# A change to a kernel

A Trainium2 kernel in Tile. Each change is traced through the code before it is run; then its result is given, and at the end why.

## The inputs

From the reference program:

~~~python
kernel_name = 'mk_seq_preln_d1_jaxref_r4_9ed6d1'
_drawn_inputs = setup_inputs
def setup_inputs(seed: int=0):
    np.random.seed(seed)
    _w = jnp.asarray
    def _L0_attn_setup():
        import jax, jax.numpy as jnp
        import numpy as np
        DIM = 256
        HEADS = 16
        DIM_HEAD = 64
        DIM_INNER = HEADS * DIM_HEAD
        def rms_norm(x, gamma):
            eps = 1e-12
            norm = jnp.maximum(jnp.linalg.norm(x, axis=-1, keepdims=True), eps)
            return x / norm * x.shape[-1] ** 0.5 * (gamma + 1.0)
        key = jax.random.key(seed)
        k1, k2, k3 = jax.random.split(key, 3)
        x = jax.random.normal(k1, (2, 512, DIM), dtype=jnp.float32)
        gamma = jnp.zeros((DIM,), dtype=jnp.float32)
        w_qkv = jax.random.normal(k2, (DIM, DIM_INNER * 3), dtype=jnp.float32) * DIM ** (-0.5)
        w_out = jax.random.normal(k3, (DIM_INNER, DIM), dtype=jnp.float32) * DIM_INNER ** (-0.5)
        return {'x': x, 'gamma': gamma, 'w_qkv': w_qkv, 'w_out': w_out}
    _L0_attn_in = _L0_attn_setup()
    def _L0_ffn_setup():
        import jax, jax.numpy as jnp
        import numpy as np
        NUM_EXPERTS = 8
        TOP_K = 2
        key = jax.random.key(seed)
        ks = jax.random.split(key, 4)
        B, S, H, F = (4, 1024, 256, 1024)
        x = jax.random.normal(ks[0], (B, S, H), dtype=jnp.float32)
        router_w = jax.random.normal(ks[1], (H, NUM_EXPERTS), dtype=jnp.float32) * 0.02
        w1 = jax.random.normal(ks[2], (H, F), dtype=jnp.float32) * 0.02
        b1 = jnp.zeros((F,), dtype=jnp.float32)
        w2 = jax.random.normal(ks[3], (F, H), dtype=jnp.float32) * 0.02
        b2 = jnp.zeros((H,), dtype=jnp.float32)
        return {'x': x, 'router_w': router_w, 'w1': w1, 'b1': b1, 'w2': w2, 'b2': b2}
    _L0_ffn_in = _L0_ffn_setup()
    _d = {'L0_attn_x': _L0_attn_in['x'], 'L0_attn_gamma': _L0_attn_in['gamma'], 'L0_attn_w_qkv': _L0_attn_in['w_qkv'], 'L0_attn_w_out': _L0_attn_in['w_out'], 'L0_ffn_router_w': _L0_ffn_in['router_w'], 'L0_ffn_w1': _L0_ffn_in['w1'], 'L0_ffn_b1': _L0_ffn_in['b1'], 'L0_ffn_w2': _L0_ffn_in['w2'], 'L0_ffn_b2': _L0_ffn_in['b2']}
    _x0 = _d['L0_attn_x']
    _d['L0_attn_x'] = jax.random.normal(jax.random.fold_in(jax.random.key(seed), 1), (8, 512, 256), dtype=_x0.dtype)
    del _x0
    return _d
def setup_inputs(seed=0):
    import zlib
    import numpy as np
    out = dict(_drawn_inputs(seed))
    spreads = {'L0_attn_gamma': (0.0, 0.416), 'L0_ffn_b1': (0.0, 0.1), 'L0_ffn_b2': (0.0, 0.1)}
    factors = {'L0_ffn_router_w': 8.0}
    for name, (base, spread) in spreads.items():
        noise = np.random.default_rng([zlib.crc32(name.encode()), seed]).standard_normal(out[name].shape)
        drawn = base * np.exp(spread * noise) if base else spread * noise
        out[name] = jnp.asarray(drawn.astype(out[name].dtype))
    for name, factor in factors.items():
        out[name] = (out[name] * factor).astype(out[name].dtype)
    return out
~~~

## The kernel

This version passes the check below. Parts that the changes do not touch are left out, as marked.

~~~python
from contextlib import ExitStack
from math import log
import concourse.bass as bass
import concourse.tile as tile
from concourse import mybir
from concourse.bass import ts
from concourse.masks import make_identity
from concourse._compat import with_exitstack
F32 = mybir.dt.float32
F32R = mybir.dt.float32r
F16 = mybir.dt.float16
U32 = mybir.dt.uint32
AF = mybir.ActivationFunctionType
ALU = mybir.AluOpType
AX = mybir.AxisListType
PSUM = bass.MemoryType.PSUM
DRAM = bass.MemoryType.DRAM
HEADS = 16
DH = 64
LN_EPS = 1e-5
NORM_EPS = 1e-12
P = 128
KEEP = False
PIN = 127
FREE = 1
RING = 4
SHIFT = 10
VW = 130
class Ordered:
    def __init__(self, tc, engine, on=False):
        self.tc, self.engine, self.on, self.last = tc, engine, on, None
    def __getattr__(self, name):
        method = getattr(self.engine, name)
        def issue(*args, **kw):
            i = method(*args, **kw)
            if self.on:
                if self.last is not None:
                    self.tc.add_manual_dep(
                        i.ins, self.last.name,
                        mybir.DependencyInfo(
                            mybir.DependencyClass.NoSync, mybir.DependencyReason.DATA
# ... lines 42 to 48 left out
    def __init__(self, tc):
        nc = tc.nc
        self.tensor = Ordered(tc, nc.tensor, True)
        self.vector, self.scalar = Ordered(tc, nc.vector), Ordered(tc, nc.scalar)
        self.gpsimd, self.sync = Ordered(tc, nc.gpsimd), Ordered(tc, nc.sync)
    def keep_order(self, on):
        for e in (self.vector, self.scalar, self.gpsimd, self.sync):
            e.on = on
# ... lines 57 to 70 left out
):
    nc = Core(tc)
    nc.keep_order(True)
    B, S, D = x.shape
    INNER = HEADS * DH
    NE = router_w.shape[1]
    NF = w1.shape[1] // P
    NT = S // P
    NC = D // P
    NP = HEADS // 2
    NTA = B * NT
    const = ctx.enter_context(tc.tile_pool(name="const", bufs=1))
    stat = ctx.enter_context(tc.tile_pool(name="stat", bufs=1))
    tiny = ctx.enter_context(tc.tile_pool(name="tiny", bufs=3))
    stage = ctx.enter_context(tc.tile_pool(name="stage", bufs=6))
    dram = ctx.enter_context(tc.tile_pool(name="dram", bufs=1, space=DRAM))
# ... lines 87 to 89 left out
    def load_x(b, queues=(nc.sync,)):
        xs[b] = const.tile([P, NT, D], F32, tag="x", name=f"x{b}", bufs=2)
        for i, q in enumerate(queues):
            rows = ts(i, NT // len(queues))
            q.dma_start(out=xs[b][:, rows, :], in_=xr[b][:, rows, :])
    def staged(name, src, eng, shape=(NC, 512)):
        t = stage.tile([P, *shape], F32, tag="stage", name=name)
        eng.dma_start(out=t, in_=src)
        return t
    wqkv_r = w_qkv.rearrange("(c p) f -> p c f", p=P)
    load_x(0, (nc.sync, nc.scalar))
    gam = const.tile([P, NC], F32, name="gam")
    nc.sync.dma_start(out=gam, in_=gamma.rearrange("(c p) -> p c", p=P))
    raw = {}
    for name, off, eng in (
        ("q0", 0, nc.scalar), ("k0", INNER, nc.sync), ("v0", 2 * INNER, nc.sync),
        ("v1", 2 * INNER + 512, nc.sync), ("q1", 512, nc.sync), ("k1", INNER + 512, nc.sync),
    ):
        raw[name] = staged(f"w_{name}", wqkv_r[:, :, off : off + 512], eng)
    load_x(1)
    w_r = const.tile([P, NC, NE], F32, name="w_r")
    nc.sync.dma_start(out=w_r, in_=router_w.rearrange("(c p) e -> p c e", p=P))
    b_1 = const.tile([P, NF], F32, name="b_1")
    nc.sync.dma_start(out=b_1, in_=b1.rearrange("(c p) -> p c", p=P))
    b_2 = const.tile([P, D], F32, name="b_2")
    nc.sync.dma_start(out=b_2, in_=b2.partition_broadcast(P))
    ident = const.tile([P, P], F32, name="ident")
    make_identity(tc.nc, ident)
    halves = const.tile([P, 2, NT], F32, name="halves")
    nc.vector.memset(halves[:, 0, :], -0.5)
    nc.vector.memset(halves[:, 1, :], 0.5)
    ones = const.tile([P, P], F32R, name="ones")
    nc.vector.memset(ones.bitcast(F32), 1.0)
    gam1 = const.tile([P, NC], F32, name="gam1")
    first = const.tile([P, 1], F32, name="first")
    nc.scalar.activation(first, ones[:, 0:1].bitcast(F32), AF.Exp)
    wqk = [const.tile([P, NC, HEADS, P], F32R, tag=f"big{i}", name=f"wqk{i}") for i in range(2)]
    wr = const.tile([P, NC, 2 * NE], F32R, name="wr")
    def split(hi, lo, src, eng):
        nc.scalar.copy(hi, src)
        eng.tensor_tensor(lo, src, hi.bitcast(F32), ALU.subtract)
    def part_qk(n, half, c):
        hs, cs = slice(half * 8, half * 8 + 8), ts("qk".index(n), DH)
        src = raw[f"{n}{half}"].rearrange("p c (h e) -> p c h e", e=DH)[:, c]
        return wqk[0][:, c, hs, cs], wqk[1][:, c, hs, cs], src
    x2d = [dram.tile([P, NT, D], F32, tag=f"x2_{b}", name=f"x2_{b}") for b in range(B)]
    yTd = [dram.tile([P, NC, 2, S], F32, tag=f"yT_{b}", name=f"yT_{b}") for b in range(B)]
    comb = stat.tile([P, B, NT], F32, name="comb")
    with ExitStack() as att:
        work = att.enter_context(tc.tile_pool(name="work", bufs=1))
        e_p = att.enter_context(tc.tile_pool(name="e", bufs=4))
        hl_p = att.enter_context(tc.tile_pool(name="hl", bufs=2))
        o_p = att.enter_context(tc.tile_pool(name="o", bufs=2))
        ps_a = att.enter_context(tc.tile_pool(name="ps_a", bufs=2, space=PSUM))
        ps_s = att.enter_context(tc.tile_pool(name="ps_s", bufs=2, space=PSUM))
        ps_o = att.enter_context(tc.tile_pool(name="ps_o", bufs=1, space=PSUM))
        ps_m = att.enter_context(tc.tile_pool(name="ps_m", bufs=3, space=PSUM))
        def ring(name):
            return [work.tile([P, S], F32R, tag=f"{name}{r}", name=f"{name}{r}") for r in range(RING)]
        KK, QQ, K1, QL = ring("KK"), ring("QQ"), ring("K1"), ring("QL")
        VT = [work.tile([P, HEADS, VW], F16, tag=f"VT{r}", name=f"VT{r}") for r in range(2 * NT)]
        wv = [work.tile([P, NC, INNER], F32R, tag=f"wv{i}", name=f"wv{i}") for i in range(2)]
        wo = [work.tile([P, NP, D], F32R, tag=f"wo{i}", name=f"wo{i}") for i in range(2)]
        MX = [work.tile([P, 32], F32, tag=f"MX{r}", name=f"MX{r}") for r in range(3)]
        xnT, O, OT, po, hl = {}, {}, {}, {}, {}
        def bank(name):
            return ps_m.tile([P, S], F32, tag="pm", name=name)
        scales, wsq = {}, {}
        def square_wv(c, j):
            if j not in wsq:
                wsq[j] = stage.tile([P, NC, 512], F32R, tag="stage", name=f"wsq{j}")
            nc.scalar.activation(
                wsq[j][:, c, :], raw[f"v{j}"][:, c, :], AF.Square, scale=gam1[:, c : c + 1]
            )
        def sum_wv():
            pn = bank("pn")
            for j in range(NP):
                for c in range(NC):
                    nc.tensor.matmul(
                        pn[:, 2 * j : 2 * j + 2], wsq[j // 4][:, c, ts(j % 4, P)], ones[:, 0:2],
                        start=(c == 0 and j == 0), stop=(c == NC - 1), skip_group_check=True,
                    )
            return pn[:, 0 : 2 * NP].rearrange("p (j two) -> p j two", two=2)[:, :, 0]
        def find_scales(pn):
            v = nc.vector
            n2 = stat.tile([P, NP], F32, name="n2")
            v.tensor_scalar(n2, pn, 1e-30, 1e36, ALU.max, ALU.min)
            u = stat.tile([P, NP], U32, name="u")
            v.tensor_scalar(u, n2.bitcast(U32), 23, None, ALU.logical_shift_right)
            v.tensor_scalar(u, u, 3, None, ALU.add)
            v.tensor_scalar(u, u, 1, None, ALU.logical_shift_right)
            s = stat.tile([P, NP], U32, name="s")
            v.tensor_scalar(s, u, -1, 202, ALU.mult, ALU.add)
            si = stat.tile([P, NP], U32, name="si")
            v.tensor_scalar(si, u, 52, None, ALU.add)
            v.tensor_scalar(s, s, 23, None, ALU.logical_shift_left)
            v.tensor_scalar(si, si, 23, None, ALU.logical_shift_left)
            scales["v"], scales["o"] = s.bitcast(F32), si.bitcast(F32)
        def spread_scales(j, eng):
            dg = stage.tile([P, 4, P], F32R, tag="stage", name=f"dg{j}")
            ps = bank(f"ps{j}")
            for i in range(4):
                k = 4 * j + i
                eng.tensor_scalar(dg[:, i, :], ident, scales["v"][:, k : k + 1], None, ALU.mult)
            for i in range(4):
                nc.tensor.matmul(ps[:, ts(i, P)], ones, dg[:, i, :], start=True, stop=True)
            return ps
        def scale_wv(c, j, ps):
            rv = raw[f"v{j}"][:, c, :]
            nc.vector.tensor_tensor(rv, rv, ps, ALU.mult)
        def split_wv(c, j, eng):
            cols = ts(j, 512)
            split(wv[0][:, c, cols], wv[1][:, c, cols], raw[f"v{j}"][:, c, :], eng)
        raw_o = {}
        def load_wo(j):
            wo_r = w_out.rearrange("(c p) d -> p c d", p=P)
            raw_o[j] = staged(f"w_o{j}", wo_r[:, ts(j, 4), :], nc.sync, (4, D))
        def split_wo(k):
            t = raw_o[k // 4][:, k % 4, :]
            nc.vector.tensor_scalar(t, t, scales["o"][:, k : k + 1], None, ALU.mult)
            split(wo[0][:, k, :], wo[1][:, k, :], t, nc.vector)
        def split_wr():
            hi, lo = wr[:, :, 0:NE], wr[:, :, NE : 2 * NE]
            split(hi, lo, w_r, nc.vector)
        norm1, norm2 = {}, {}
        def new_norm(norm, b, tag):
            norm[b] = [tiny.tile([P, NT], F32, tag=f"{n}{tag}", name=n) for n in ("nm", "ssq")]
        def square(nm, ssq, xt, t):
            sq = e_p.tile([P, D], F32, tag="e", name="sq")
            c = slice(t, t + 1)
            nc.scalar.activation(sq, xt[:, t, :], AF.Square, bias=nm[:, c], accum_out=ssq[:, c])
        def sums1(b, ts_):
            if b not in norm1:
                new_norm(norm1, b, 1)
            nm = norm1[b][0][:, ts_]
            nc.vector.tensor_reduce(nm, xs[b][:, ts_, :], AX.X, ALU.add)
            nc.vector.tensor_scalar_mul(nm, nm, -1.0 / D)
        def scale1(b):
            ssq = norm1[b][1]
            t = tiny.tile([P, 2, NT], F32, tag="pow1", name="pow1")
            nc.vector.tensor_scalar(t[:, 0, :], ssq, 1.0 / D, LN_EPS, ALU.mult, ALU.add)
            nc.vector.tensor_scalar_max(t[:, 1, :], ssq, 1e-30)
            nc.gpsimd.tensor_tensor(t, t, halves, ALU.pow)
            norm1[b] += [t[:, 1, :], t[:, 0, :]]
        def scale1_length(b):
            norm, rstd = norm1[b][2:]
            nc.vector.tensor_mul(norm, norm, rstd)
        def scale1_floor(b):
            nc.vector.tensor_scalar_max(norm1[b][2], norm1[b][2], NORM_EPS)
        def scale1_invert(b):
            nc.vector.reciprocal(norm1[b][2], norm1[b][2])
        def scale1_product(b):
            norm, rstd = norm1[b][2:]
            nc.vector.scalar_tensor_tensor(norm, rstd, float(D) ** 0.5, norm, ALU.mult, ALU.mult)
        SCALE1 = (scale1, scale1_length, scale1_floor, scale1_invert, scale1_product)
        xn = {}
        def normalize(norm, b, t, tag):
            if t == 0:
                xn[tag, b] = work.tile([P, NT, D], F32, tag="xn", name=f"{tag}{b}")
            nm, _, sc = norm[b][:3]
            c = slice(t, t + 1)
            nc.vector.tensor_scalar(
                xn[tag, b][:, t, :], xs[b][:, t, :], nm[:, c], sc[:, c], ALU.add, ALU.mult
            )
        def transpose_x(b, c):
            if c == 0:
                xnT[b] = work.tile([P, NC, 2, S], F32R, tag="xnT", name=f"xnT{b}")
            pt = bank("pt")
            for t in range(NT):
                nc.tensor.transpose(pt[:, ts(t, P)], xn["x", b][:, t, ts(c, P)], ident)
            g = gam1[:, c : c + 1]
            hi, lo = xnT[b][:, c, 0, :], xnT[b][:, c, 1, :]
            return (
                lambda: nc.scalar.activation(hi, pt, AF.Copy, scale=g),
                lambda: nc.vector.scalar_tensor_tensor(
                    lo, pt, g, hi.bitcast(F32), ALU.mult, ALU.subtract
                ),
            )
        PARTS = ((0, 0), (1, 0), (0, 1))
        def make_v(b, t, j):
            pm = bank("pv")
            k = 0
            for c in range(NC):
                for i, m in PARTS:
                    nc.tensor.matmul(
                        pm, xnT[b][:, c, i, ts(t, P)], wv[m][:, c, ts(j, 512)],
                        start=(k == 0), stop=(k == 3 * NC - 1),
                    )
                    k += 1
            vt = VT[(b % 2) * NT + t][:, 8 * j : 8 * j + 8, :]
            src = pm.rearrange("p (h e) -> p h e", e=DH)
            return (
                lambda: nc.scalar.copy(vt[:, :, 0:DH], src),
                lambda: nc.vector.tensor_tensor(
                    vt[:, :, DH + 2 : VW], src, vt[:, :, 0:DH], ALU.subtract
                ),
            )
        def qkv(g):
            b, h = divmod(g, HEADS)
            pm = bank("pqk")
            k = 0
            for c in range(NC):
                for i, m in PARTS:
                    nc.tensor.matmul(
                        pm, wqk[m][:, c, h, :], xnT[b][:, c, i, :],
                        start=(k == 0), stop=(k == 3 * NC - 1),
                    )
                    k += 1
            r = g % RING
            kk, qq, k1, ql = KK[r], QQ[r], K1[r], QL[r]
            def copy(dst, src):
                nc.sync.dma_start(out=dst.bitcast(F32), in_=src.bitcast(F32))
            def high():
                nc.scalar.copy(kk, pm)
                copy(qq[0:DH, :], kk[0:DH, :])
                copy(k1[0:DH, :], kk[DH:P, :])
                copy(qq[DH:P, :], kk[0:DH, :])
            def low():
                nc.vector.tensor_tensor(ql, pm, kk.bitcast(F32), ALU.subtract)
                copy(kk[0:DH, :], ql[DH:P, :])
            return high, low
        def find_max(g, t):
            r = g % RING
            pa = ps_a.tile([P, S], F32, tag="pa", name="pa")
            nc.tensor.matmul(pa, QQ[r][0:DH, ts(t, P)], K1[r][0:DH, :], start=True, stop=True)
            mx = MX[g % len(MX)]
            return lambda: nc.vector.tensor_reduce(
                mx[:, t : t + 1], pa, AX.X, ALU.max, negate=True
            )
        def place_max(g):
            mt = tiny.tile([32, P], F32, tag="mt", name=f"mt{g}")
            for i in range(4):
                nc.vector.transpose(mt[:, ts(i, 32)], MX[g % len(MX)][ts(i, 32), :])
            nc.vector.tensor_scalar_add(mt[0:NT, :], mt[0:NT, :], SHIFT * log(2.0) * DH**0.5)
            dst = QL[g % RING][DH : DH + 1, :].bitcast(F32)
            nc.sync.dma_start(out=dst.rearrange("o (t q) -> o t q", t=NT), in_=mt[0:NT, :])
        def scores(g, c):
            r = g % RING
            ps = ps_s.tile([P, S], F32, tag="ps", name="ps")
# ... lines 329 to 332 left out
            if c == 0:
                hl[g] = [
                    hl_p.tile([P, NT, S], F16, tag=f"e{i}", name=f"e{i}_{g}") for i in range(2)
                ]
            hi, lo = hl[g][0][:, c, :], hl[g][1][:, c, :]
            e = e_p.tile([P, S], F32, tag="e", name="e")
            def exp():
                nc.scalar.activation(e, ps, AF.Exp, scale=DH**-0.5)
                nc.scalar.activation(hi, ps, AF.Exp, scale=DH**-0.5)
            return exp, lambda eng: eng.tensor_tensor(lo, e, hi, ALU.subtract)
        def weigh(g, c):
            b, h = divmod(g, HEADS)
            if c == 0:
                po[g] = ps_o.tile([P, NT, P], F32, tag="po", name=f"po{g}")
# ... lines 347 to 357 left out
        def divide(g):
            h = g % HEADS
            hl.pop(g)
            rden = tiny.tile([P, NT, 1], F32, tag="rden", name="rden")
            nc.vector.reciprocal(rden, po[g][:, :, DH : DH + 1])
            if h % 2 == 0:
                O[g // 2] = o_p.tile([P, NT, P], F32, tag="O", name=f"O{g // 2}")
            nc.vector.tensor_tensor(
                O[g // 2][:, :, ts(h % 2, DH)], po.pop(g)[:, :, 0:DH],
                rden.to_broadcast([P, NT, DH]), ALU.mult,
            )
        def transpose_o(p):
            pt = bank("pot")
            for t in range(NT):
                nc.tensor.transpose(pt[:, ts(t, P)], O[p][:, t, :], ident)
            O.pop(p)
            OT[p] = stage.tile([P, 2, S], F32R, tag="stage", name=f"OT{p}")
            hi, lo = OT[p][:, 0, :], OT[p][:, 1, :]
            return (
                lambda: nc.scalar.copy(hi, pt),
                lambda: nc.vector.tensor_tensor(lo, pt, hi.bitcast(F32), ALU.subtract),
            )
        def project(b, half, t):
            pm = bank("pp")
            k = 0
# ... lines 383 to 396 left out
            def add():
                nc.vector.scalar_tensor_tensor(
                    xt, pm[:, :D], 1.0, xt, ALU.mult, ALU.add, accum_out=nm
                )
                nc.sync.dma_start(out=x2d[b][:, t, :], in_=xt)
                nc.vector.tensor_scalar_mul(nm, nm, -1.0 / D)
            return None, add
        def square1(b, t):
            square(*norm1[b][:2], xs[b], t)
        def square2(b, t):
            square(*norm2[b][:2], xs[b], t)
        def scale2(b):
            t = tiny.tile([P, NT], F32, tag="pow2", name="pow2")
            nc.vector.tensor_scalar(t, norm2[b][1], 1.0 / D, LN_EPS, ALU.mult, ALU.add)
            nc.gpsimd.tensor_tensor(t, t, halves[:, 0, :], ALU.pow)
            norm2[b].append(t)
        yTs, lgT = {}, {}
        def transpose_y(b, c):
# ... lines 415 to 417 left out
            yT = stage.tile([P, 2, S], F32R, tag="stage", name=f"yT{b}_{c}")
            yTs[b, c] = yT
            hi, lo = yT[:, 0, :], yT[:, 1, :]
            def high():
                nc.scalar.copy(hi, py)
                nc.sync.dma_start(out=yTd[b][:, c, 0], in_=hi.bitcast(F32))
            def low():
                nc.vector.tensor_tensor(lo, py, hi.bitcast(F32), ALU.subtract)
                nc.sync.dma_start(out=yTd[b][:, c, 1], in_=lo.bitcast(F32))
            return high, low
        def router_logits(b):
# ... lines 429 to 439 left out
            lgT[b] = e_p.tile([2 * NE, S], F32, tag="e", name="lgT")
            return lambda: nc.scalar.copy(lgT[b], pl[0 : 2 * NE, :]), None
        def transpose_logits(b):
            pr = bank("pr")
            for t in range(NT):
                nc.tensor.transpose(
                    pr[:, ts(t, 2 * NE)], lgT[b][:, ts(t, P)], ident[0 : 2 * NE, 0 : 2 * NE]
                )
            lg = tiny.tile([P, NT, 2 * NE], F32, tag="lg", name="lg")
            lgs[b] = lg
            return None, lambda: nc.vector.tensor_copy(lg, pr[:, 0 : NT * 2 * NE])
        lgs = {}
        def route(b):
            prob = tiny.tile([P, NT, NE], F32, tag="prob", name="prob")
            one = tiny.tile([P, NT, 1], F32, tag="one", name="one")
            best = tiny.tile([P, NT, 8], F32, tag="best", name="best")
            tops, v = best[:, :, 0:2], nc.vector
            ones8 = one.to_broadcast([P, NT, NE])
            def best_of(t):
                v.max(best[:, t, :], prob[:, t, :])
            return [
                lambda: v.tensor_tensor(
                    prob, lgs[b][:, :, 0:NE], lgs[b][:, :, NE : 2 * NE], ALU.add
                ),
                lambda: v.tensor_reduce(one, prob, AX.X, ALU.max),
                lambda: v.tensor_tensor(prob, prob, ones8, ALU.subtract),
                lambda: nc.scalar.activation(prob, prob, AF.Exp),
                lambda: v.tensor_reduce(one, prob, AX.X, ALU.add),
                lambda: v.reciprocal(one, one),
                lambda: v.tensor_tensor(prob, prob, ones8, ALU.mult),
                lambda: [best_of(t) for t in range(NT)],
                lambda: v.tensor_reduce(one, tops, AX.X, ALU.add),
                lambda: v.reciprocal(one, one),
                lambda: v.tensor_tensor(tops, tops, one.to_broadcast([P, NT, 2]), ALU.mult),
                lambda: v.tensor_reduce(comb[:, b, :], tops, AX.X, ALU.add),
            ]
        def both(fn, *args):
            for part in fn(*args):
                if part is not None:
                    part()
        for r in range(len(MX)):
            nc.gpsimd.memset(MX[r], 0.0)
        for r in range(RING):
            nc.gpsimd.memset(K1[r][DH : DH + 1, :].bitcast(F32), 1.0)
        for r in range(2 * NT):
            nc.gpsimd.memset(VT[r][:, :, DH : DH + 2], 1.0)
        for t in range(NT):
            sums1(0, slice(t, t + 1))
            square(*norm1[0], xs[0], t)
        nc.vector.tensor_scalar_add(gam1, gam, 1.0)
        scale1(0)
        for c in range(NC):
            split(*part_qk("q", 0, c), nc.vector)
        for c in range(NC):
            split(*part_qk("k", 0, c), nc.gpsimd)
        for fn in SCALE1[1:]:
            fn(0)
        for t in range(NT):
            normalize(norm1, 0, t, "x")
        for c in range(NC):
            square_wv(c, 0)
        for c in range(NC):
            both(transpose_x, 0, c)
        for c in range(NC):
            square_wv(c, 1)
        both(qkv, 0)
        pn = sum_wv()
        both(qkv, 1)
        find_scales(pn)
        for j in range(2):
            ps = spread_scales(j, nc.vector)
            for c in range(NC):
                scale_wv(c, j, ps)
            for c in range(NC):
                split_wv(c, j, (nc.vector, nc.gpsimd)[c])
        units = {}
        def at(slot, pos, fn, *args):
            units.setdefault((slot, pos), []).append((fn, args))
        bits = ([], [])
        def bit(row, slot, fn, *args):
            bits[row].append((slot, fn, args))
        def take(s, n=1):
            for row in bits:
                for _ in range(n):
                    if row and row[0][0] <= s:
                        _, fn, args = row.pop(0)
                        fn(*args)
        routes = {}
        def route_step(b, k):
            if k == 0:
                routes[b] = route(b)
            routes[b][k]()
        NH = B * HEADS
        for b in range(B):
            s0 = b * HEADS
            for p in range(NP - (b == B - 1)):
                at(s0 + 2 * p + 3, "a", transpose_o, b * NP + p)
            when = ((10, "a"), (10, "b"), (11, "b"), (12, "a"))
            if b == B - 1:
                when = ((12, "b"), (13, "b"), (14, "a"), (14, "b"))
            for t, (slot, pos) in enumerate(when):
                at(s0 + slot, pos, project, b, 0, t)
            for i in range(2 * NT):
                if b == 0:
                    at(-2 + i // 4, "b", make_v, b, i // 2, i % 2)
                else:
                    at(s0 - 3 + (i + 1) // 2, "ba"[i % 2], make_v, b, i // 2, i % 2)
            if b + 1 < B:
                for t, (slot, pos) in enumerate(((18, "a"), (18, "b"), (19, "b"), (20, "a"))):
                    at(s0 + slot, pos, project, b, 1, t)
                    bit(1, s0 + slot + (0.5 if pos == "a" else 1), square2, b, t)
                bit(1, s0 + 20.5, scale2, b)
                for t in range(NT):
                    bit(1, s0 + 20.5, normalize, norm2, b, t, "y")
                if b + 2 < B:
                    bit(1, s0 + 21, load_x, b + 2)
                for c in range(NC):
                    at(s0 + 23 + c, "ba"[c], transpose_y, b, c)
                at(s0 + 24, "b", router_logits, b)
                at(s0 + 26, "a", transpose_logits, b)
                for k in range(12):
                    bit(1, s0 + 26.5, route_step, b, k)
                for t in range(NT):
                    bit(0, s0 + 7, sums1, b + 1, slice(t, t + 1))
                    bit(0, s0 + 7, square1, b + 1, t)
                for fn in SCALE1:
                    bit(0, s0 + 7, fn, b + 1)
                for t in range(NT):
                    bit(0, s0 + 7, normalize, norm1, b + 1, t, "x")
                for c in range(NC):
                    at(s0 + 12, "ab"[c], transpose_x, b + 1, c)
        def run(slot, pos):
            later = []
            for fn, args in units.pop((slot, pos), []):
                parts = fn(*args)
                if slot < 0:
                    finish([parts])
                elif parts:
                    later.append(parts)
            return later
        def finish(later):
            for parts in later:
                for part in parts:
                    if part is not None:
                        part()
        yT, x2, hs, res, ffn_w, ffn_raw = {}, {}, {}, {}, {}, {}
        def load_w(n, j):
            if n not in ffn_w:
                shape = [P, 2, NC, NF * P] if n == 1 else [P, 2, NF, D]
                ffn_w[n] = const.tile(shape, F32R, tag=f"big{n - 1}", name=f"w{n}s")
            if n == 1:
                if j == 0:
                    ffn_raw[n] = work.tile([P, 2, NC, 512], F32, tag="xnT", name="w_1")
                t = ffn_raw[n][:, j]
                src = w1.rearrange("(c p) f -> p c f", p=P)[:, :, ts(j, 512)]
            else:
                pool, tag = ((const, "x"), (work, "xn"))[j]
                bufs = {"bufs": 2} if j == 0 else {}
                t = pool.tile([P, NT, D], F32, tag=tag, name=f"w_2{j}", **bufs)
                src = w2.rearrange("(c p) d -> p c d", p=P)[:, ts(j, 4), :]
            nc.sync.dma_start(out=t, in_=src)
            ffn_raw[n, j] = t
        def split_w(n, j, i, eng):
            w, t = ffn_w[n], ffn_raw[n, j]
            if n == 1:
                split(w[:, 0, i, ts(j, 512)], w[:, 1, i, ts(j, 512)], t[:, i, :], eng)
            else:
                r, q = slice(4 * j + 2 * i, 4 * j + 2 * i + 2), slice(2 * i, 2 * i + 2)
                split(w[:, 0, r, :], w[:, 1, r, :], t[:, q, :], eng)
        def load_y(b):
            yT[b] = []
            if b % 2:
                both_c = work.tile([P, NC, 2, S], F32R, tag="xnT", name=f"y_{b}")
            for c in range(NC):
                if b % 2:
                    t = both_c[:, c]
                else:
                    t = stage.tile([P, 2, S], F32R, tag="stage", name=f"y_{b}_{c}")
                nc.sync.dma_start(out=t.bitcast(F32), in_=yTd[b][:, c])
                yT[b].append(t)
        def load_x2(b):
            x2[b] = hl_p.tile([P, NT, D], F32, tag="e0", name=f"x2s_{b}")
            nc.sync.dma_start(out=x2[b], in_=x2d[b])
        def expand(b, f):
            if f < NT:
                t = work.tile([P, 2, S], F32R, tag=f"VT{b % 2 * NT + f}", name=f"h{b}_{f}")
                hs[b, f] = t[:, 0, :], t[:, 1, :]
            else:
                hs[b, f] = tuple(
                    work.tile([P, S], F32R, tag=f"{n}{f - NT}", name=f"{n}{b}_{f}")
                    for n in (("KK", "QQ"), ("K1", "QL"))[b % 2]
                )
            if f % 2 == 0:
                ph = ps_s.tile([P, S], F32, tag="ps", name="ph")
            else:
                ph = ps_a.tile([P, S], F32, tag="pa", name="ph")
# ... lines 636 to 643 left out
            h = e_p.tile([P, S], F32, tag="e", name="h")
            hi, lo = hs[b, f]
            def gelu():
                for dst in (h, hi):
                    nc.scalar.activation(dst, ph, AF.Gelu_apprx_tanh, bias=b_1[:, f : f + 1])
            return gelu, lambda: nc.vector.tensor_tensor(lo, h, hi.bitcast(F32), ALU.subtract)
        def contract(b, t):
            if t == 0:
                res[b] = hl_p.tile([P, NT, D], F32, tag="e1", name=f"res{b}")
# ... lines 653 to 661 left out
            r = res[b][:, t, :]
            nc.vector.tensor_tensor(r, pf[:, :D], b_2, ALU.add)
            nc.vector.scalar_tensor_tensor(
                r, r, comb[:, b, t : t + 1], x2[b][:, t, :], ALU.mult, ALU.add
            )
            nc.sync.dma_start(out=outr[b][:, t, :], in_=r)
        for j in range(2):
            at(NH - 4, "d", load_w, 1, j)
            at(NH - 4, "d", load_w, 2, j)
        for n in (1, 2):
            for j in range(2):
                for i in range(2):
                    if n == 1:
                        bit(1, NH - 2 + j * 0.5, split_w, n, j, i, nc.vector)
        at(NH - 1, "d", load_y, 0)
        for c in range(NC):
            bit(0, 0, split, *part_qk("q", 1, c), nc.vector)
            bit(0, 0, split, *part_qk("k", 1, c), nc.gpsimd)
        bit(0, 0, split_wr)
        for j in range(2):
            bit(0, 1, load_wo, j)
        for k in range(NP):
            bit(0, 2, split_wo, k)
        for row in bits:
            row.sort(key=lambda item: item[0])
        before, max3 = [], None
        for s in range(-2, NH + 1):
            if s == FREE:
                nc.keep_order(KEEP)
            if s == PIN:
                nc.keep_order(True)
            live = 0 <= s < NH
            ahead = 0 <= s + 2 < NH
            if live:
                exp0, low0 = scores(s, 0)
                exp1, low1 = scores(s, 1)
            if max3:
                max3()
                place_max(s + 1)
            finish(before)
            if live:
                exp0()
            if ahead:
                max0 = find_max(s + 2, 0)
            more = 1 < s + 3 < NH
            if more:
                high_qk, low_qk = qkv(s + 3)
# ... lines 709 to 732 left out
            if ahead:
                max2 = find_max(s + 2, 2)
            if 0 <= s - 1 < NH:
                for c in range(NT):
                    weigh(s - 1, c)
            if live:
                exp3()
                low3(nc.vector if s == NH - 1 else nc.gpsimd)
            if ahead:
                max2()
            take(s + 0.5)
            take(s + 0.5)
            run(s, "d")
            before = run(s, "b")
            if 0 <= s - 1 < NH:
                divide(s - 1)
            max3 = find_max(s + 2, 3) if ahead else None
            take(s + 0.7)
        finish(before)
        take(NH + 9, 99)
        b = B - 1
        tail = []
        for t in range(NT):
            tail += [(split_w, 2, t // 2, t % 2, nc.vector), (both, project, b, 1, t)]
        tail += [(square2, b, t) for t in range(NT)] + [(scale2, b), None, None]
        tail += [(normalize, norm2, b, t, "y") for t in range(NT)] + [None, None]
        for c in range(NC):
            tail += [(both, transpose_y, b, c), None]
        tail += [(both, router_logits, b), None, None, (both, transpose_logits, b), None]
        tail += [(route_step, b, k) for k in range(12)]
        nc.scalar.activation(first, ones[:, 0:1].bitcast(F32), AF.Gelu_apprx_tanh)
        first_rows = expand(0, 0)
        both(transpose_o, NH // 2 - 1)
        finish([first_rows])
        def step(fn, *args):
            fn(*args)
            if tail:
                item = tail.pop(0)
                if item is not None:
                    item[0](*item[1:])
        for bb in range(B + 1):
# ... lines 774 to 784 left out
_INS = [
# ... lines 786 to 788 left out
_OUTS = [((8, 512, 256), "float32")]
def kernel(**inputs):
# ... lines 791 to 796 left out
    arrays, args = {}, []
    for name in _INS:
        a = _np.ascontiguousarray(inputs[name])
        arrays[f"in_{name}_dram"] = a
        args.append(
            nc.dram_tensor(
# ... lines 803 to 805 left out
    for i, (shape, dtype) in enumerate(_OUTS):
        dt = _mybir.dt.from_np(_np.dtype(dtype))
        args.append(nc.dram_tensor(f"out_{i}_dram", shape, dt, kind="ExternalOutput").ap())
# ... lines 809 to 814 left out
~~~

## The check

Each version is built for the chip and then run in the instruction-level simulator with its race detector on. The run must end, and the outputs must be finite and agree with the reference within bounds. A version can fail by a data race, a semaphore race, a deadlock, NaN or inf, wrong values, a read of memory that it has not written, or a refusal by the build. The simulator fills memory that was never written with NaN and refuses most reads of bytes that still belong to an earlier tile. Tile gives a tile its slot at its first write; tiles of one tag take their slots in the order in which the code first writes them, while other ready work may be reordered; a deadlock over slots is found when the kernel is built. The race detector takes semaphore waits and drains, with what follows from them, as order. Queue order serves between TensorE's matmuls and transposes, except in the row-tile case below; on another engine it does not order a compute instruction's write after an earlier compute instruction's read, whatever the distance. It also counts as data races, when nothing orders them, two engines on one PSUM bank and 32-partition quadrant, reads included; two matmuls from different row tiles of one tiling mode into one bank and quadrant; and two Pool instructions in which different Q7 cores both read or both write the same 16 partitions, the cores being counted from each operand's start partition. A wait on an engine's compute instruction covers its earlier compute instructions. Most reads of SBUF or PSUM bytes last written under another tensor's name are refused, padding included.

## Change 1, to the kernel above

~~~diff
--- before.py
+++ after.py
@@ -22,7 +22,9 @@
 P = 128
 KEEP = False
 PIN = 127
-FREE = 1
+FREE = 3
+V1 = 3
+WARM = 0
 RING = 4
 SHIFT = 10
 VW = 130
@@ -106,13 +108,13 @@
         ("v1", 2 * INNER + 512, nc.sync), ("q1", 512, nc.sync), ("k1", INNER + 512, nc.sync),
     ):
         raw[name] = staged(f"w_{name}", wqkv_r[:, :, off : off + 512], eng)
-    load_x(1)
     w_r = const.tile([P, NC, NE], F32, name="w_r")
-    nc.sync.dma_start(out=w_r, in_=router_w.rearrange("(c p) e -> p c e", p=P))
     b_1 = const.tile([P, NF], F32, name="b_1")
-    nc.sync.dma_start(out=b_1, in_=b1.rearrange("(c p) -> p c", p=P))
     b_2 = const.tile([P, D], F32, name="b_2")
-    nc.sync.dma_start(out=b_2, in_=b2.partition_broadcast(P))
+    def load_small():
+        nc.sync.dma_start(out=w_r, in_=router_w.rearrange("(c p) e -> p c e", p=P))
+        nc.sync.dma_start(out=b_1, in_=b1.rearrange("(c p) -> p c", p=P))
+        nc.sync.dma_start(out=b_2, in_=b2.partition_broadcast(P))
     ident = const.tile([P, P], F32, name="ident")
     make_identity(tc.nc, ident)
     halves = const.tile([P, 2, NT], F32, name="halves")
@@ -122,12 +124,14 @@
     nc.vector.memset(ones.bitcast(F32), 1.0)
     gam1 = const.tile([P, NC], F32, name="gam1")
     first = const.tile([P, 1], F32, name="first")
+    cold = const.tile([P, 256], F16, name="cold")
+    nc.gpsimd.memset(cold, 0.0)
     nc.scalar.activation(first, ones[:, 0:1].bitcast(F32), AF.Exp)
     wqk = [const.tile([P, NC, HEADS, P], F32R, tag=f"big{i}", name=f"wqk{i}") for i in range(2)]
     wr = const.tile([P, NC, 2 * NE], F32R, name="wr")
     def split(hi, lo, src, eng):
         nc.scalar.copy(hi, src)
-        eng.tensor_tensor(lo, src, hi.bitcast(F32), ALU.subtract)
+        return lambda: eng.tensor_tensor(lo, src, hi.bitcast(F32), ALU.subtract)
     def part_qk(n, half, c):
         hs, cs = slice(half * 8, half * 8 + 8), ts("qk".index(n), DH)
         src = raw[f"{n}{half}"].rearrange("p c (h e) -> p c h e", e=DH)[:, c]
@@ -161,56 +165,59 @@
             nc.scalar.activation(
                 wsq[j][:, c, :], raw[f"v{j}"][:, c, :], AF.Square, scale=gam1[:, c : c + 1]
             )
-        def sum_wv():
-            pn = bank("pn")
-            for j in range(NP):
+        def sum_wv(j):
+            pn = bank(f"pn{j}")
+            for i in range(4):
                 for c in range(NC):
                     nc.tensor.matmul(
-                        pn[:, 2 * j : 2 * j + 2], wsq[j // 4][:, c, ts(j % 4, P)], ones[:, 0:2],
-                        start=(c == 0 and j == 0), stop=(c == NC - 1), skip_group_check=True,
+                        pn[:, 2 * i : 2 * i + 2], wsq[j][:, c, ts(i, P)], ones[:, 0:2],
+                        start=(c == 0 and i == 0), stop=(c == NC - 1), skip_group_check=True,
                     )
-            return pn[:, 0 : 2 * NP].rearrange("p (j two) -> p j two", two=2)[:, :, 0]
-        def find_scales(pn):
+            return None, lambda: find_scales(j, pn[:, 0:8].rearrange("p (i two) -> p i two", two=2))
+        def find_scales(j, pn):
             v = nc.vector
-            n2 = stat.tile([P, NP], F32, name="n2")
-            v.tensor_scalar(n2, pn, 1e-30, 1e36, ALU.max, ALU.min)
-            u = stat.tile([P, NP], U32, name="u")
+            n2 = stat.tile([P, 4], F32, name=f"n2_{j}")
+            v.tensor_scalar(n2, pn[:, :, 0], 1e-30, 1e36, ALU.max, ALU.min)
+            u = stat.tile([P, 4], U32, name=f"u_{j}")
             v.tensor_scalar(u, n2.bitcast(U32), 23, None, ALU.logical_shift_right)
             v.tensor_scalar(u, u, 3, None, ALU.add)
             v.tensor_scalar(u, u, 1, None, ALU.logical_shift_right)
-            s = stat.tile([P, NP], U32, name="s")
+            s = stat.tile([P, 4], U32, name=f"s_{j}")
             v.tensor_scalar(s, u, -1, 202, ALU.mult, ALU.add)
-            si = stat.tile([P, NP], U32, name="si")
+            si = stat.tile([P, 4], U32, name=f"si_{j}")
             v.tensor_scalar(si, u, 52, None, ALU.add)
             v.tensor_scalar(s, s, 23, None, ALU.logical_shift_left)
             v.tensor_scalar(si, si, 23, None, ALU.logical_shift_left)
-            scales["v"], scales["o"] = s.bitcast(F32), si.bitcast(F32)
-        def spread_scales(j, eng):
-            dg = stage.tile([P, 4, P], F32R, tag="stage", name=f"dg{j}")
+            scales[j] = s.bitcast(F32), si.bitcast(F32)
+        diag = {}
+        def place_scales(j):
+            diag[j] = stage.tile([P, 4, P], F32R, tag="stage", name=f"dg{j}")
+            for i in range(4):
+                nc.scalar.activation(
+                    diag[j][:, i, :], ident, AF.Copy, scale=scales[j][0][:, i : i + 1]
+                )
+        def spread_scales(j):
             ps = bank(f"ps{j}")
             for i in range(4):
-                k = 4 * j + i
-                eng.tensor_scalar(dg[:, i, :], ident, scales["v"][:, k : k + 1], None, ALU.mult)
-            for i in range(4):
-                nc.tensor.matmul(ps[:, ts(i, P)], ones, dg[:, i, :], start=True, stop=True)
-            return ps
+                nc.tensor.matmul(ps[:, ts(i, P)], ones, diag[j][:, i, :], start=True, stop=True)
+            return None, lambda: [scale_wv(c, j, ps) for c in range(NC)]
         def scale_wv(c, j, ps):
             rv = raw[f"v{j}"][:, c, :]
             nc.vector.tensor_tensor(rv, rv, ps, ALU.mult)
         def split_wv(c, j, eng):
             cols = ts(j, 512)
-            split(wv[0][:, c, cols], wv[1][:, c, cols], raw[f"v{j}"][:, c, :], eng)
+            return split(wv[0][:, c, cols], wv[1][:, c, cols], raw[f"v{j}"][:, c, :], eng)
         raw_o = {}
         def load_wo(j):
             wo_r = w_out.rearrange("(c p) d -> p c d", p=P)
             raw_o[j] = staged(f"w_o{j}", wo_r[:, ts(j, 4), :], nc.sync, (4, D))
         def split_wo(k):
             t = raw_o[k // 4][:, k % 4, :]
-            nc.vector.tensor_scalar(t, t, scales["o"][:, k : k + 1], None, ALU.mult)
-            split(wo[0][:, k, :], wo[1][:, k, :], t, nc.vector)
+            nc.vector.tensor_scalar(t, t, scales[k // 4][1][:, k % 4 : k % 4 + 1], None, ALU.mult)
+            return split(wo[0][:, k, :], wo[1][:, k, :], t, nc.vector)
         def split_wr():
             hi, lo = wr[:, :, 0:NE], wr[:, :, NE : 2 * NE]
-            split(hi, lo, w_r, nc.vector)
+            return split(hi, lo, w_r, nc.vector)
         norm1, norm2 = {}, {}
         def new_norm(norm, b, tag):
             norm[b] = [tiny.tile([P, NT], F32, tag=f"{n}{tag}", name=n) for n in ("nm", "ssq")]
@@ -477,6 +484,9 @@
             for part in fn(*args):
                 if part is not None:
                     part()
+        warm = bank("warm")
+        for i in range(WARM):
+            nc.tensor.matmul(warm[:, 0:256], cold[:, 0:P], cold, start=True, stop=True)
         for r in range(len(MX)):
             nc.gpsimd.memset(MX[r], 0.0)
         for r in range(RING):
@@ -488,42 +498,83 @@
             square(*norm1[0], xs[0], t)
         nc.vector.tensor_scalar_add(gam1, gam, 1.0)
         scale1(0)
-        for c in range(NC):
-            split(*part_qk("q", 0, c), nc.vector)
-        for c in range(NC):
-            split(*part_qk("k", 0, c), nc.gpsimd)
+        lows = [split(*part_qk("q", 0, c), nc.vector) for c in range(NC)]
+        lows += [split(*part_qk("k", 0, c), nc.gpsimd) for c in range(NC)]
+        for low in lows:
+            low()
         for fn in SCALE1[1:]:
             fn(0)
         for t in range(NT):
             normalize(norm1, 0, t, "x")
         for c in range(NC):
             square_wv(c, 0)
-        for c in range(NC):
-            both(transpose_x, 0, c)
+        parts = [transpose_x(0, c) for c in range(NC)]
+        _, scales0 = sum_wv(0)
+        high0, low0 = qkv(0)
+        for high, _ in parts:
+            high()
+        for _, low in parts:
+            low()
+        scales0()
+        high1, low1 = qkv(1)
+        high0()
+        place_scales(0)
+        low0()
+        _, scale0 = spread_scales(0)
+        high1()
+        high2, low2 = qkv(2)
+        low1()
+        scale0()
+        lows = [split_wv(c, 0, (nc.vector, nc.gpsimd)[c]) for c in range(NC)]
+        for low in lows:
+            low()
+        maxes = [find_max(0, t) for t in range(2)]
+        v0 = make_v(0, 0, 0)
+        high2()
+        maxes[0]()
+        maxes[1]()
+        maxes = [find_max(0, t) for t in range(2, NT)]
+        v1 = make_v(0, 1, 0)
+        v0[0]()
+        maxes[0]()
+        maxes[1]()
+        place_max(0)
+        low2()
+        v0[1]()
+        max0 = find_max(1, 0)
+        v2 = make_v(0, 2, 0)
+        v1[0]()
+        max0()
+        v1[1]()
+        max1 = find_max(1, 1)
+        v3 = make_v(0, 3, 0)
+        v2[0]()
+        max1()
+        v2[1]()
+        max2 = find_max(1, 2)
+        max2()
+        max3 = find_max(1, 3)
         for c in range(NC):
             square_wv(c, 1)
-        both(qkv, 0)
-        pn = sum_wv()
-        both(qkv, 1)
-        find_scales(pn)
-        for j in range(2):
-            ps = spread_scales(j, nc.vector)
-            for c in range(NC):
-                scale_wv(c, j, ps)
-            for c in range(NC):
-                split_wv(c, j, (nc.vector, nc.gpsimd)[c])
         units = {}
         def at(slot, pos, fn, *args):
             units.setdefault((slot, pos), []).append((fn, args))
         bits = ([], [])
         def bit(row, slot, fn, *args):
             bits[row].append((slot, fn, args))
+        held = []
         def take(s, n=1):
+            last = held[:]
+            held.clear()
             for row in bits:
                 for _ in range(n):
                     if row and row[0][0] <= s:
                         _, fn, args = row.pop(0)
-                        fn(*args)
+                        rest = fn(*args)
+                        if rest:
+                            held.append(rest)
+            for rest in last:
+                rest()
         routes = {}
         def route_step(b, k):
             if k == 0:
@@ -540,9 +591,9 @@
             for t, (slot, pos) in enumerate(when):
                 at(s0 + slot, pos, project, b, 0, t)
             for i in range(2 * NT):
-                if b == 0:
-                    at(-2 + i // 4, "b", make_v, b, i // 2, i % 2)
-                else:
+                if b == 0 and i % 2:
+                    at(V1 + i // 2, "b", make_v, b, i // 2, 1)
+                elif b > 0:
                     at(s0 - 3 + (i + 1) // 2, "ba"[i % 2], make_v, b, i // 2, i % 2)
             if b + 1 < B:
                 for t, (slot, pos) in enumerate(((18, "a"), (18, "b"), (19, "b"), (20, "a"))):
@@ -572,9 +623,7 @@
             later = []
             for fn, args in units.pop((slot, pos), []):
                 parts = fn(*args)
-                if slot < 0:
-                    finish([parts])
-                elif parts:
+                if parts:
                     later.append(parts)
             return later
         def finish(later):
@@ -602,10 +651,12 @@
         def split_w(n, j, i, eng):
             w, t = ffn_w[n], ffn_raw[n, j]
             if n == 1:
-                split(w[:, 0, i, ts(j, 512)], w[:, 1, i, ts(j, 512)], t[:, i, :], eng)
+                return split(w[:, 0, i, ts(j, 512)], w[:, 1, i, ts(j, 512)], t[:, i, :], eng)
             else:
                 r, q = slice(4 * j + 2 * i, 4 * j + 2 * i + 2), slice(2 * i, 2 * i + 2)
-                split(w[:, 0, r, :], w[:, 1, r, :], t[:, q, :], eng)
+                return split(w[:, 0, r, :], w[:, 1, r, :], t[:, q, :], eng)
+        def both_w(*args):
+            split_w(*args)()
         def load_y(b):
             yT[b] = []
             if b % 2:
@@ -677,15 +728,22 @@
         for c in range(NC):
             bit(0, 0, split, *part_qk("q", 1, c), nc.vector)
             bit(0, 0, split, *part_qk("k", 1, c), nc.gpsimd)
-        bit(0, 0, split_wr)
+        bit(0, 3, split_wr)
+        at(0, "b", sum_wv, 1)
+        bit(1, 1.1, place_scales, 1)
+        at(1, "b", spread_scales, 1)
+        for c in range(NC):
+            bit(1, 2.1, split_wv, c, 1, (nc.vector, nc.gpsimd)[c])
+        at(2, "d", load_x, 1)
         for j in range(2):
-            bit(0, 1, load_wo, j)
+            at(2, "d", load_wo, j)
+        at(3, "d", load_small)
         for k in range(NP):
-            bit(0, 2, split_wo, k)
+            bit(0, 4, split_wo, k)
         for row in bits:
             row.sort(key=lambda item: item[0])
-        before, max3 = [], None
-        for s in range(-2, NH + 1):
+        before = [v3]
+        for s in range(NH + 1):
             if s == FREE:
                 nc.keep_order(KEEP)
             if s == PIN:
@@ -750,10 +808,11 @@
             take(s + 0.7)
         finish(before)
         take(NH + 9, 99)
+        take(NH + 9)
         b = B - 1
         tail = []
         for t in range(NT):
-            tail += [(split_w, 2, t // 2, t % 2, nc.vector), (both, project, b, 1, t)]
+            tail += [(both_w, 2, t // 2, t % 2, nc.vector), (both, project, b, 1, t)]
         tail += [(square2, b, t) for t in range(NT)] + [(scale2, b), None, None]
         tail += [(normalize, norm2, b, t, "y") for t in range(NT)] + [None, None]
         for c in range(NC):
~~~

### Trace

1. The diff, hunk by hunk.
- Constants: `FREE` goes from 1 to 3; `V1 = 3` and `WARM = 0` are added.
- Loads: `load_x(1)` leaves the prologue; the DMAs into `w_r`, `b_1`, `b_2` move into `load_small`.
- `cold` [128, 256] F16 is added with a Pool memset; `split` now returns its subtraction as a closure.
- Value scales: `sum_wv(j)`, `find_scales(j, pn)`, `place_scales(j)` and `spread_scales(j)` work per half, on tags `stage` and `pm`; `split_wv`, `split_wo` and `split_wr` return closures.
- A `warm` bank is named, with a loop of `WARM` matmuls.
- Prologue: the `both(...)` calls become hand-placed highs and lows over `pm`, `pa`, `xnT0` and rings 0 to 2.
- `take` gains `held`; `make_v` for b = 0 is moved; `run` loses its negative-slot case; `split_w` returns a closure and `both_w` calls it.
- Schedule: `split_wr` at 3, `sum_wv` at (0, "b"), `place_scales` at 1.1, `load_x` and `load_wo` at (2, "d"), `load_small` at (3, "d"), `split_wo` at 4; the loop starts at 0 with `before = [v3]`.
- After the loop: an extra `take(NH + 9)`, and `both_w` in the tail.

2. `cold` and `warm`. `range(WARM)` is empty, so `warm` is never written and takes no slot of `pm`. `cold` is written by Pool and read by nobody. Its 512 bytes per partition are small growth. Harmless.

3. Tag `stage`, six buffers. The raw weights q0, k0, v0, v1, q1, k1 fill all six. `wsq0` takes a slot once a split has finished with q0 or k0, and both lows of those splits are called before `square_wv(c, 0)`. `dg0` takes the other. `wsq1` comes after `split_wv(c, 0)`, when v0, `wsq0` and `dg0` have all had their last readers. At slot 2 the holders are v1, `dg1` and the two `w_o` tiles, with q1 and k1 at most, which is six. This tag closes.

4. The scales. `pn[:, 0:8]` viewed as (i two) gives four pairs, and `pn[:, :, 0]` gives four columns, matching `n2` [128, 4]. The first matmul alone has `start`. The Trainium skill (PSUM) says that such a matmul clears the bits of the whole 2 KiB bank over its quadrants, so later columns overwrite at c = 0 and add at c = 1. `place_scales` reads SBUF through ScalarE with a [128, 1] scale, which is legal. The arithmetic closes.

5. Prologue order, traced line by line. `parts = [transpose_x(0, c) for c in range(NC)]` emits transposes only. The writes of `xnT[0]` sit in the returned closures: `nc.scalar.activation(hi, pt, ...)` and `scalar_tensor_tensor(lo, pt, ...)`. Next comes `sum_wv(0)`, then `high0, low0 = qkv(0)`, and only then `for high, _ in parts: high()`. Does `qkv(0)` read `xnT[0]` at once? Its body calls `nc.tensor.matmul(pm, wqk[m][:, c, h, :], xnT[b][:, c, i, :], ...)` directly; the copies out of `pm` are deferred. So six matmuls are recorded as readers of `xnT0` while nothing has written it. In the old code `both(transpose_x, 0, c)` finished every write first.

6. What does that make of the dependencies? The highs and lows, recorded after those readers, become writes after reads: high c = 0 must wait for the c = 0 matmuls of `qkv(0)`, and low c = 0 likewise.

7. Banks of `pm`, three buffers. First writes in order: `pt` for c = 0, `pt` for c = 1, `pn0`, then `pqk` for g = 0. The fourth needs a release.
- Bank of `pt` c = 0: its readers are high 0 and low 0, which wait on the c = 0 matmuls of `qkv(0)`.
- Bank of `pt` c = 1: its readers are high 1 and low 1, which wait on the c = 1 matmuls, later in the same stream.
- Bank of `pn0`: its reader is the `n2` instruction in `scales0()`, on `nc.vector`.

8. Can `n2` go early and free the third bank? `nc.keep_order(True)` is in force, since `FREE` acts only inside the loop. `Ordered` adds a dependency from each Vector instruction to its predecessor (part of that method is left out; the printed part shows the `add_manual_dep` on `self.last`). The lows are called before `scales0()`, so `n2` is behind both. Those wait for `qkv(0)`, whose first matmul waits for a bank. Every release leads back to it: a cycle over slots, met while the kernel is scheduled.

9. Could the scheduler fail on the unwritten operand first? The first `qkv(0)` matmul is already held by its output bank, so it never issues to read `xnT0`. If tracing itself refused a read of a tile without a writer, the failure would count as a read of unwritten memory. The Trainium skill does not say which happens.

10. `split_wr` against `load_small`. Row 0 holds four items at 0, then `split_wr` at 3. At s = 0 three printed takes run, and by s = 1 the four are gone. At s = 3 the printed order is `take(s + 0.5)`, `take(s + 0.5)`, `run(s, "d")`. The first take, unless an unseen earlier one does it, pops `split_wr` and emits `nc.scalar.copy(hi, w_r)`; `load_small` is emitted by the `run` after it. This is a second read with no earlier writer, later in the code than step 5.

11. Remaining places. `take` runs held closures from the previous call after issuing the new ones, and the final `take(NH + 9)` drains the last. `make_v` for b = 0, j = 1 falls at slots 3 to 6. Heads 8 to 15 use that half, and head 8 is first weighed in slot 9, so it is ready. `load_x(1)` at slot 2 precedes `sums1` at 7. `split_wo`, eight items from slot 4, ends well before `project` at 10. `b_1` and `b_2` are needed only in the final stage. None of these adds a fault.

12. Weighing. The reordered `qkv(0)` is certain on every schedule: it reads `xnT0` before its writes are recorded, and with three `pm` banks its output waits on readers that wait on it. That should stop the build as a deadlock. The nearest alternative is a refusal or NaN for reading an unwritten `xnT0` or, later, `w_r`. The forecast is a failure by deadlock, with the unwritten read second.

Verdict before the run: it deadlocks (chance of passing: 3 in 100).

### Result

The version deadlocked.

~~~text
DeadlockException: Deadlock detected!
Tile pqk_258 (needed by I-259, InstMatmult from kernel.py::37) is waiting for a slot of tag 'pm' of pool 'ps_m' (bufs=3); all of that tag's slots are held by pn0_249, pt_239, pt_244.
If the tiles on a line above must be live at the same time, raise bufs= for their tag or give some of them another tag.
  line 868, in kernel: with _tile.TileContext(nc, schedule_with_timeline_sim=True) as tc:
~~~

## Trying a fix

Steps 5 to 8 found it: `pqk_258` waits at I-259 while `pt_239`, `pt_244` and `pn0_249` fill `pm` (bufs=3). `qkv(0)` must follow the writes of `xnT0`. Step 10 names the same slip at `split_wr`, which must follow `load_small`.

~~~diff
--- before.py
+++ after.py
@@ -511,9 +511,9 @@
         parts = [transpose_x(0, c) for c in range(NC)]
         _, scales0 = sum_wv(0)
-        high0, low0 = qkv(0)
         for high, _ in parts:
             high()
         for _, low in parts:
             low()
+        high0, low0 = qkv(0)
         scales0()
         high1, low1 = qkv(1)
@@ -729,5 +729,5 @@
             bit(0, 0, split, *part_qk("q", 1, c), nc.vector)
             bit(0, 0, split, *part_qk("k", 1, c), nc.gpsimd)
-        bit(0, 3, split_wr)
+        bit(0, 3.6, split_wr)
         at(0, "b", sum_wv, 1)
         bit(1, 1.1, place_scales, 1)
~~~

The highs and lows now depend only on transposes, so both `pt` banks come free for `pqk` of heads 0 and 1, and `pn0` frees at `n2` for `ps0`. The later `pm` and `pa` requests each follow their releasing reads. `split_wr` waits for the take at 3.7, after `load_small`. The remaining risk is a race or slot cycle in the reordered loop, partly left out, that the first deadlock hid. Chance of passing: 82 in 100.

The patched version passed the check.

The pass confirms that the slot cycle is gone; the patched version was not run on a chip. It cures the fault: `sum_wv(0)` still precedes the evacuations, and only the placing of `qkv(0)` ahead of them is given up. The 3.6 for `split_wr` was not tested alone; moving `load_small` to slot 2 is another place to mend. "depend only on transposes" is too narrow: the lows also read `hi`, and both read `gam1`.

## Why change 1 failed

The deciding rule is Tile's: a slot is released only after all accessors of its tile, and an instruction's accesses are recorded in the order in which the code issues them, so a write placed after a read waits for it. Before the change `both(transpose_x, 0, c)` protected these lines, since it ran every evacuation before `both(qkv, 0)` issued a matmul.

On a chip. The build stops while the instructions are being ordered, so no program exists and nothing reaches a chip.

The trace in hindsight. Steps 5 to 8 decided it and hold. Step 8 rested partly on the left-out end of `Ordered`. Step 9 left open whether an unwritten operand would be refused first; the result settles that the slot deadlock is what is reported.

Step 10's second fault, `split_wr` emitted at slot 3 ahead of `load_small`, was never run alone. In the patched version `bit(0, 3.6, split_wr)` cannot be taken by `take(s + 0.5)` at s = 3, and the printed `take(s + 0.7)` comes after `run(s, "d")`, so the load into `w_r` is emitted first.

To carry over. When a helper is split into matmuls or transposes issued now and evacuations returned as closures, check that the closures writing a tile are called before any code that reads it, and count the PSUM slots held until they are called.
